# A change to a kernel

A Trainium2 kernel in Tile for eight cores. Each change is traced through the code before it is run; then its result is given, and at the end why.

## The inputs

From the reference program:

~~~python
kernel_name = 'mk_metaformer_d1_conv_nhwc256_r2_9c6d52'
~~~

The reference program's inputs, by name, type and shape, before any split over the cores:

~~~text
x: bfloat16 [1, 256, 64, 128]
L0_conv_protein_pair: bfloat16 [1, 256, 256, 64]
L0_conv_compound_pair: bfloat16 [1, 64, 64, 64]
L0_conv_z_mask: bfloat16 [1, 256, 64, 1]
L0_conv_ln_w: bfloat16 [128]
L0_conv_ln_b: bfloat16 [128]
L0_conv_lnc_w: bfloat16 [64]
L0_conv_lnc_b: bfloat16 [64]
L0_conv_gate_w: bfloat16 [128, 64]
L0_conv_gate_b: bfloat16 [64]
L0_conv_lin_w: bfloat16 [128, 64]
L0_conv_lin_b: bfloat16 [64]
L0_conv_eg_w: bfloat16 [128, 128]
L0_conv_eg_b: bfloat16 [128]
L0_conv_as_w: bfloat16 [64, 128]
L0_conv_as_b: bfloat16 [128]
L0_ffn_Wr: bfloat16 [128, 8]
L0_ffn_br: bfloat16 [8]
L0_ffn_ln_g: bfloat16 [8, 128]
L0_ffn_ln_b: bfloat16 [8, 128]
L0_ffn_W1: bfloat16 [8, 128, 512]
L0_ffn_b1: bfloat16 [8, 512]
L0_ffn_W2: bfloat16 [8, 512, 128]
L0_ffn_b2: bfloat16 [8, 128]
~~~

## The kernel

This version passes the check below.

~~~python
import concourse.bass as bass
import concourse.tile as tile
from concourse import mybir
from concourse.masks import make_identity
BF = mybir.dt.bfloat16
F32 = mybir.dt.float32
AF = mybir.ActivationFunctionType
OP = mybir.AluOpType
AX = mybir.AxisListType
CORES = ("core_a", "core_b", "hbm")
GROUPS = [list(range(8))]
I32 = mybir.dt.int32
C0 = 0.25
CAP = 64
def input_shard_spec():
    return {
        "x": (None, None, CORES, None),
        "L0_conv_z_mask": (None, None, CORES, None),
        "L0_conv_protein_pair": (None, None, None, CORES),
        "L0_conv_compound_pair": (None, None, None, CORES),
    }
def bc(ap, shape):
    return ap.to_broadcast(shape)
def kernel(tc, ins, outs):
    nc = tc.nc
    V, S, G, T, Y = nc.vector, nc.scalar, nc.gpsimd, nc.tensor, nc.sync
    out = outs[0]
    p = "L0_conv_"
    f = "L0_ffn_"
    ins = {k: v[tuple(slice(None) for _ in v.shape)] for k, v in ins.items()}
    x = ins["x"][0].rearrange("(h p) j d -> h p j d", p=128)
    with (
        tc.sbuf_pool(name="cst", bufs=1) as cst,
        tc.sbuf_pool(name="wk", bufs=2) as wk,
        tc.sbuf_pool(name="hb", bufs=3) as hb,
        tc.psum_pool(name="ps", bufs=2) as ps,
        tc.tile_pool(name="dr", bufs=1, space=bass.MemoryType.DRAM) as dr,
    ):
        xs = cst.tile([128, 2, 8, 128], BF, name="xs")
        pp = cst.tile([128, 2, 256, 8], BF, name="pp")
        w1r = cst.tile([128, 8, 512], BF, name="w1r")
        w2 = cst.tile([128, 8, 4, 128], BF, name="w2")
        vz = cst.tile([2, 128], BF, name="vz")
        wcat = cst.tile([128, 256], BF, name="wcat")
        bcat = cst.tile([1, 256], BF, name="bcat")
        msk = cst.tile([128, 2, 8], BF, name="msk")
        wr = cst.tile([128, 8], BF, name="wr")
        br = cst.tile([1, 8], BF, name="br")
        cp = cst.tile([64, 64, 8], BF, name="cp")
        vrow = cst.tile([18, 128], BF, name="vrow")
        asw = cst.tile([64, 128], BF, name="asw")
        asb = cst.tile([1, 128], BF, name="asb")
        b1 = cst.tile([1, 8, 512], BF, name="b1")
        b2d = cst.tile([128, 4, 128], BF, name="b2d")
        ident = cst.tile([128, 128], BF, name="ident")
        make_identity(nc, ident[:])
        G.dma_start(out=bcat[:, 0:64], in_=ins[p + "gate_b"].unsqueeze(0))
        G.dma_start(out=bcat[:, 64:192], in_=ins[p + "eg_b"].unsqueeze(0))
        G.dma_start(out=bcat[:, 192:256], in_=ins[p + "lin_b"].unsqueeze(0))
        G.dma_start(out=msk[:], in_=ins[p + "z_mask"][0].rearrange("(h p) j o -> p h (j o)", p=128))
        for h in range(2):
            Y.dma_start(out=xs[:, h], in_=x[h])
        S.dma_start(out=vz[0:1, :], in_=ins[p + "ln_w"].unsqueeze(0))
        S.dma_start(out=vz[1:2, :], in_=ins[p + "ln_b"].unsqueeze(0))
        S.dma_start(out=wcat[:, 0:64], in_=ins[p + "gate_w"])
        S.dma_start(out=wcat[:, 64:192], in_=ins[p + "eg_w"])
        S.dma_start(out=wcat[:, 192:256], in_=ins[p + "lin_w"])
        S.dma_start(out=wr[:], in_=ins[f + "Wr"])
        for h in range(2):
            Y.dma_start(out=pp[:, h], in_=ins[p + "protein_pair"][0, 128 * h:128 * h + 128])
        Y.dma_start(out=cp[:], in_=ins[p + "compound_pair"][0])
        Y.dma_start(out=w1r[:], in_=ins[f + "W1"].rearrange("e d h -> d e h"))
        Y.dma_start(out=w2[:].rearrange("k e c d -> k e (c d)"), in_=ins[f + "W2"].rearrange("e (k c) d -> k e (c d)", c=4))
        Y.dma_start(out=vrow[0:8, :], in_=ins[f + "ln_g"])
        Y.dma_start(out=vrow[8:16, :], in_=ins[f + "ln_b"])
        for k in range(2):
            Y.dma_start(out=vrow[16:17, 64 * k:64 * k + 64], in_=ins[p + "lnc_w"].unsqueeze(0))
            Y.dma_start(out=vrow[17:18, 64 * k:64 * k + 64], in_=ins[p + "lnc_b"].unsqueeze(0))
        Y.dma_start(out=asw[:], in_=ins[p + "as_w"])
        Y.dma_start(out=asb[:], in_=ins[p + "as_b"].unsqueeze(0))
        Y.dma_start(out=br[:], in_=ins[f + "br"].unsqueeze(0))
        Y.dma_start(out=b1[:].rearrange("p e h -> p (e h)"), in_=ins[f + "b1"].rearrange("e h -> (e h)").unsqueeze(0))
        S.preload_act_table(AF.Gelu)
        orow = cst.tile([1, 2, 128], BF, name="orow")
        V.memset(orow[:, 0], 1.0 / (128 * C0))
        V.memset(orow[:, 1], 1.0)
        c0 = cst.tile([128, 1], F32, name="c0")
        V.memset(c0[:], C0)
        ones = cst.tile([128, 128], BF, name="ones")
        G.memset(ones[:], 1.0)
        mh = cst.tile([128, 16], F32, name="mh")
        G.tensor_scalar(out=mh[:], in0=msk[:].rearrange("p h j -> p (h j)"), scalar1=0.5, scalar2=0.0, op0=OP.mult, op1=OP.add)
        mhx = cst.tile([128, 16, 64], BF, name="mhx")
        G.tensor_copy(out=mhx[:], in_=bc(mh[:].unsqueeze(2), [128, 16, 64]))
        G.memset(b2d[:], 0.0)
        for t in range(4):
            o = 64 * (t % 2) + 8 * t
            Y.dma_start(out=b2d[o:o + 8, t, :], in_=ins[f + "b2"])
        tag = cst.tile([128, 8, 8], I32, name="tag")
        G.iota(tag[:], pattern=[[0, 8], [-1, 8]], base=7, channel_multiplier=0)
        it = cst.tile([128, 64], F32, name="it")
        G.iota(it[:], pattern=[[1, 64]], base=-256, channel_multiplier=0, allow_small_or_imprecise_dtypes=True)
        islot = cst.tile([128, 64, 8], BF, name="islot")
        G.tensor_copy(out=islot[:], in_=bc(it[:].unsqueeze(2), [128, 64, 8]))
        pslot = cst.tile([128, 1], F32, name="pslot")
        for k in range(2):
            G.iota(pslot[64 * k:64 * k + 64, :], pattern=[[0, 1]], base=-256, channel_multiplier=1, allow_small_or_imprecise_dtypes=True)
        tri = cst.tile([128, 128], BF, name="tri")
        G.memset(tri[:], 1.0)
        G.affine_select(out=tri[:], in_=tri[:], pattern=[[1, 128]], compare_op=OP.is_gt, fill=0.0, base=0, channel_multiplier=-1)
        cpT = cst.tile([128, 4, 2, 64], BF, name="cpT")
        G.memset(cpT[:], 0.0)
        asd = cst.tile([128, 2, 128], BF, name="asd")
        G.memset(asd[:], 0.0)
        def tp_tile():
            return ps.tile([128, 1024], BF, tag="tp", name="tp")
        def tpf_tile():
            return ps.tile([128, 512], F32, tag="tp", name="tpf")
        def mm_tile():
            return ps.tile([128, 1024], F32, tag="mm", name="mm")
        def y_tile(dt=F32):
            return ps.tile([128, 512 if dt == F32 else 1024], dt, tag="y", name="y")
        def ln_chain(s, n, nt, specs, rs, nm):
            w = nt * len(specs)
            me, mo, qe, qo = s[:, :, 1], s[:, :, 4], s[:, :, 2], s[:, :, 5]
            d = wk.tile([128, nt], F32, tag=f"d{nt}", name="d")
            q = wk.tile([128, nt], F32, tag=f"q{nt}", name="q")
            v = wk.tile([128, w], F32, tag=f"v{w}", name="v")
            a = wk.tile([128, w], F32, tag=f"a{w}", name="a")
            L = []
            TT = lambda o, i0, i1, op: L.append(lambda: V.tensor_tensor(out=o, in0=i0, in1=i1, op=op))
            TS = lambda o, i0, s1, s2, op0, op1=OP.bypass: L.append(lambda: V.tensor_scalar(out=o, in0=i0, scalar1=s1, scalar2=s2, op0=op0, **({} if s2 is None else {"op1": op1})))
            ST = lambda o, i0, sc, i1, op0, op1: L.append(lambda: V.scalar_tensor_tensor(out=o, in0=i0, scalar=sc, in1=i1, op0=op0, op1=op1))
            TT(d[:], me, mo, OP.subtract)
            TT(q[:], qe, qo, OP.add)
            for k, (mul, eps) in enumerate(specs):
                sl = slice(nt * k, nt * k + nt)
                ST(v[:, sl], d[:], 0.25 * mul, d[:], OP.mult, OP.mult)
                TS(a[:, sl], q[:], mul / n, eps, OP.mult, OP.add)
            if nm is not None:
                TT(nm, me, mo, OP.add)
            TT(v[:], v[:], a[:], OP.add)
            if nm is not None:
                TS(nm, nm, -0.5, None, OP.mult)
            TS(rs.bitcast(I32), v[:].bitcast(I32), -0.5, float(0x5F3759DF), OP.mult, OP.add)
            TT(v[:], v[:], rs, OP.mult)
            ST(a[:], v[:], 0.5, rs, OP.mult, OP.mult)
            ST(rs, a[:], -1.5, rs, OP.add, OP.mult)
            ST(v[:], a[:], -1.5, v[:], OP.add, OP.mult)
            ST(a[:], v[:], 0.5, rs, OP.mult, OP.mult)
            ST(rs, a[:], -1.5, rs, OP.add, OP.mult)
            return L
        def run(*lists):
            lists = [list(l) for l in lists]
            while any(lists):
                for l in lists:
                    if l:
                        l.pop(0)()
        def fold_mat(eng, g, s, nm):
            mt = cst.tile([128, 128], BF, name=nm)
            eng.tensor_scalar(out=mt[:], in0=ident[:], scalar1=g, scalar2=s, op0=OP.mult, op1=OP.add)
            return mt
        st = cst.tile([128, 16, 6], F32, name="st")
        send1 = [cst.tile([128, 8, 8, 8], BF, name=f"send1_{h}") for h in range(2)]
        recv1 = [cst.tile([128, 8, 8, 8], BF, name=f"recv1_{h}") for h in range(2)]
        send2 = [cst.tile([128, 8, 8, 8], BF, name=f"send2_{h}") for h in range(2)]
        recv2 = [cst.tile([128, 8, 8, 8], BF, name=f"recv2_{h}") for h in range(2)]
        gm = cst.tile([128, 2, 8, 128], BF, name="gm")
        ppT = cst.tile([128, 8, 2, 256], BF, name="ppT")
        w1 = cst.tile([128, 8, 512], BF, name="w1")
        wz = cst.tile([128, 256], BF, name="wz")
        csb = cst.tile([128, 16], F32, name="csb")
        lgx = cst.tile([128, 2, 8, 8], F32, name="lgx")
        asbc = cst.tile([128, 128], BF, name="asbc")
        flat = lambda t: t[:].rearrange("p r a b -> p r (a b)")
        with (
            tc.collective(replica_groups=GROUPS, shared_outs=[t[:] for t in recv1 + recv2], sems=4) as cc,
            tc.manual_schedule(engines={mybir.EngineType.PE}),
        ):
            def send(k, dst, src):
                return cc.remote_dma_broadcast_einops(flat(dst), flat(src), remote_sem=cc.sems[k], rearrange="R p S f -> S p R f")
            vt = tp_tile()
            T.transpose(vt[:, 0:2], vz[:], ident[0:2, 0:2])
            vec = cst.tile([128, 2], F32, name="vecz")
            S.copy(out=vec[:], in_=vt[:, 0:2])
            sg = cst.tile([128, 2], F32, name="sgz")
            S.activation(out=sg[:, 0:1], in_=vec[:, 0:1], func=AF.Identity, scale=-1.0 / 128)
            S.activation(out=sg[:, 1:2], in_=vec[:, 1:2], func=AF.Identity, scale=1.0 / (128 * C0), bias=sg[:, 0:1])
            mz = cst.tile([128, 128], BF, name="mz")
            S.activation(out=mz[:], in_=ident[:], func=AF.Identity, scale=vec[:, 0:1], bias=sg[:, 1:2])
            rr, nms = [], []
            for h in range(2):
                for j in range(8):
                    V.bn_stats(out=st[:, h * 8 + j], in_=xs[:, h, j])
                nm = wk.tile([128, 8], F32, tag="nm8", name="nm")
                r = wk.tile([128, 8], F32, tag="r8", name="r")
                run(ln_chain(st[:, h * 8:h * 8 + 8], 128, 8, [(1.0 + 1e-5, 1e-11)], r[:], nm[:]))
                rr.append(r)
                nms.append(nm)
            xrs = []
            for h in range(2):
                xt = y_tile(BF)
                for j in range(8):
                    T.transpose(xt[:, 128 * j:128 * j + 128], xs[:, h, j], ident[:])
                xr = wk.tile([128, 1024], BF, tag="xr", name="xr")
                S.copy(out=xr[:], in_=xt[:])
                xrs.append(xr)
            m = mm_tile()
            T.matmul(m[:, 0:256], mz[:], wcat[:], start=True, stop=False)
            T.matmul(m[:, 0:256], orow[:, 0], bcat[:], start=False, stop=True)
            S.copy(out=wz[:], in_=m[:, 0:256])
            def pair_T(c):
                pt = y_tile(BF)
                ptv = pt[:].rearrange("p (c k i) -> p c k i", c=2, k=2)
                for k in range(2):
                    for kh in range(2):
                        for ih in range(2):
                            T.transpose(ptv[:, k, kh, 128 * ih:128 * ih + 128], pp[:, ih, 128 * kh:128 * kh + 128, c + k], ident[:])
                S.copy(out=ppT[:, c], in_=ptv[:, 0])
                V.tensor_copy(out=ppT[:, c + 1], in_=ptv[:, 1])
            pair_T(0)
            xTs = []
            def normalise(h):
                xh = wk.tile([128, 8, 128], BF, tag="xh", name="xh")
                for j in range(8):
                    (G if j in (2, 4, 7) else V).tensor_scalar(out=xh[:, j], in0=xs[:, h, j], scalar1=nms[h][:, j:j + 1], scalar2=rr[h][:, j:j + 1], op0=OP.add, op1=OP.mult)
                xt = tp_tile()
                xT = wk.tile([128, 1024], BF, tag="xT", name="xT")
                for j in range(8):
                    T.transpose(xt[:, 128 * j:128 * j + 128], xh[:, j], ident[:])
                S.activation(out=xT[:, 0:512], in_=xt[:, 0:512], func=AF.Identity, bias=c0[:], scale=1.0)
                V.tensor_scalar(out=xT[:, 512:1024], in0=xt[:, 512:1024], scalar1=C0, scalar2=None, op0=OP.add)
                xTs.append(xT)
            def gates_mm(h):
                ab = wk.tile([128, 8, 64], BF, tag="ab", name="ab")
                te = wk.tile([128, 8, 192], BF, tag="te", name="te")
                for q in range(2):
                    m = mm_tile()
                    mv = m[:].rearrange("p (t c) -> p t c", t=4)
                    for k in range(4):
                        j = 4 * q + k
                        T.matmul(mv[:, k], xTs[h][:, 128 * j:128 * j + 128], wz[:], start=True, stop=True)
                    js = slice(4 * q, 4 * q + 4)
                    S.activation(out=te[:, js], in_=mv[:, :, 0:192], func=AF.Tanh, scale=0.5)
                    V.scalar_tensor_tensor(out=ab[:, js], in0=te[:, js, 0:64], scalar=1.0, in1=mhx[:, 8 * h + 4 * q:8 * h + 4 * q + 4], op0=OP.add, op1=OP.mult)
                    V.tensor_tensor(out=send1[h][:, :, js, :].rearrange("p s j c -> p j s c"), in0=ab[:, js].rearrange("p j (s c) -> p j s c", s=8),
                                    in1=mv[:, :, 192:256].rearrange("p j (s c) -> p j s c", s=8), op=OP.mult)
                inc1.append(send(h, recv1[h], send1[h]))
                for j in range(8):
                    G.tensor_scalar(out=gm[:, h, j], in0=te[:, j, 64:192], scalar1=1.0, scalar2=mh[:, h * 8 + j:h * 8 + j + 1], op0=OP.add, op1=OP.mult)
            inc1 = []
            normalise(0)
            gates_mm(0)
            normalise(1)
            gates_mm(1)
            for h in range(2):
                cc.wait_inc(cc.sems[h], inc1[h], acquire=[recv1[h][:]])
            ct = y_tile(BF)
            for c in range(8):
                q, k = divmod(c, 2)
                T.transpose(ct[64 * k:64 * k + 64, 64 * q:64 * q + 64], cp[:, :, c], ident[0:64, 0:64])
            for k in range(2):
                V.tensor_copy(out=cpT[64 * k:64 * k + 64, :, k, :], in_=ct[64 * k:64 * k + 64, 0:256].rearrange("p (q j) -> p q j", q=4))
            for c in range(2, 8, 2):
                pair_T(c)
            vt = y_tile(BF)
            T.transpose(vt[:, 0:18], vrow[:], ident[0:18, 0:18])
            vec = cst.tile([128, 18], F32, name="vece")
            V.tensor_copy(out=vec[:], in_=vt[:, 0:18])
            sge = cst.tile([128, 8], F32, name="sge")
            se = cst.tile([128, 8], F32, name="se")
            V.tensor_scalar(out=sge[:], in0=vec[:, 0:8], scalar1=-1.0 / 128, scalar2=None, op0=OP.mult)
            V.scalar_tensor_tensor(out=se[:], in0=vec[:, 8:16], scalar=1.0 / (128 * C0), in1=sge[:], op0=OP.mult, op1=OP.add)
            mc = cst.tile([64, 128], BF, name="mc")
            lb = cst.tile([64, 128], BF, name="lb")
            for k in range(2):
                V.tensor_scalar(out=mc[:, 64 * k:64 * k + 64], in0=ident[0:64, 0:64], scalar1=-1.0 / 64, scalar2=vec[0:64, 16:17], op0=OP.add, op1=OP.mult)
            V.tensor_scalar(out=lb[:], in0=ones[0:64, :], scalar1=vec[0:64, 17:18], scalar2=None, op0=OP.mult)
            mes = [fold_mat(G, vec[:, e:e + 1], se[:, e:e + 1], f"me{e}") for e in range(8)]
            m = y_tile()
            for h in range(2):
                for j in range(8):
                    T.matmul(m[:, 64 * h + 8 * j:64 * h + 8 * j + 8], xrs[h][:, 128 * j:128 * j + 128], wr[:], start=True, stop=True)
            T.matmul(m[:, 128:136], ones[:], wr[:], start=True, stop=True)
            T.matmul(m[:, 136:144], orow[:, 1], br[:], start=True, stop=True)
            V.tensor_copy(out=lgx[:].rearrange("p h j e -> p (h j e)"), in_=m[:, 0:128])
            V.tensor_copy(out=csb[:], in_=m[:, 128:144])
            inc2 = []
            for ih in range(2):
                if ih == 1:
                    m = y_tile()
                    T.matmul(m[:, 0:128], mc[:], asw[:], start=True, stop=True)
                    T.matmul(m[:, 128:256], lb[:], asw[:], start=True, stop=False)
                    T.matmul(m[:, 128:256], orow[:, 1], asb[:], start=False, stop=True)
                    for k in range(2):
                        sl = slice(64 * k, 64 * k + 64)
                        S.copy(out=asd[sl, k], in_=m[sl, 0:128])
                    S.copy(out=asbc[:], in_=m[:, 128:256])
                at = tp_tile()
                for c in range(8):
                    q, k = divmod(c, 2)
                    T.transpose(at[64 * k:64 * k + 64, 128 * q:128 * q + 128],
                                recv1[ih][:, :, :, c].rearrange("p r j -> p (r j)"), ident[:])
                abT = wk.tile([128, 4, 128], BF, tag="abT", name="abT")
                S.copy(out=abT[:], in_=at[:, 0:512].rearrange("p (q i) -> p q i", q=4))
                bl = mm_tile()
                bv = bl[:, 0:512].rearrange("p (c j) -> p c j", c=8)
                for c in range(8):
                    for kh in range(2):
                        T.matmul(bv[:, c], ppT[:, c, kh, 128 * ih:128 * ih + 128],
                                 recv1[kh][:, :, :, c].rearrange("p r j -> p (r j)"), start=(c == 0 and kh == 0), stop=False, skip_group_check=True)
                for q in range(4):
                    last = T.matmul(bv[:, 2 * q:2 * q + 2], abT[:, q], cpT[:, q], start=False, stop=(q == 3), skip_group_check=True)
                src = bl[:, 0:512].rearrange("p (c r j) -> p r j c", c=8, r=8)
                V.tensor_copy(out=send2[ih][:, 0:4], in_=src[:, 0:4])
                S.copy(out=send2[ih][:, 4:8], in_=src[:, 4:8])
                inc2.append(send(2 + ih, recv2[ih], send2[ih]))
            for ih in range(2):
                cc.wait_inc(cc.sems[2 + ih], inc2[ih], acquire=[recv2[ih][:]])
        tt = cst.tile([128, 16, 128], F32, name="tt")
        xf = cst.tile([128, 16, 128], BF, name="xf")
        sel = cst.tile([128, 16, 8], BF, name="sel")
        pw = cst.tile([128, 4, 64], BF, name="pw")
        cmax = cst.tile([128, 4], BF, name="cmax")
        fin = cst.tile([128, 16, 128], BF, name="fin")
        st2 = cst.tile([128, 16, 6], F32, name="st2")
        st3 = cst.tile([128, 16, 6], F32, name="st3")
        rows = [dr.tile([64, 128], BF, name=f"rows{g}") for g in range(4)]
        xcs, pwts, mys = {}, {}, {}
        class unit:
            def __init__(self, t0, nt):
                self.t0, self.nt = t0, nt
                self.h, self.j0 = divmod(t0, 8)
                self.s2, self.s3 = st2[:, t0:t0 + nt], st3[:, t0:t0 + nt]
                w = lambda sh, tag, dt=F32: wk.tile([128] + sh, dt, tag=f"{tag}{nt}", name=tag)
                self.r, self.nm, self.r2, self.nr = w([nt], "r"), w([nt], "nm"), w([2 * nt], "r2"), w([nt], "nr")
                self.bl = w([nt, 64], "bl", BF)
                big = lambda t4, t8: wk.tile([128, nt, 128], BF, tag=t4 if nt == 4 else t8, name=t4)
                self.cu, self.cv, self.cT = big("cu4", "xh"), big("cv4", "xr"), big("cT4", "xT")
                self.lg, self.l2, self.mx, self.ms = w([nt, 8], "lg"), w([nt, 8], "l2"), w([nt, 8], "mx"), w([nt], "ms")
                self.ti = w([nt, 8], "ti", I32)
                self.m = {}
            def bn(self):
                return [lambda k=k: V.bn_stats(out=self.s2[:, k], in_=recv2[self.h][:, :, self.j0 + k, :]) for k in range(self.nt)]
            def c1(self):
                return ln_chain(self.s2, 64, self.nt, [(1.0, 1e-5)], self.r[:], None)
            def blc(self, k0, eng):
                (S.copy if eng is S else eng.tensor_copy)(out=self.bl[:, k0:k0 + 4].rearrange("p j (d c) -> p j d c", d=8),
                                                          in_=recv2[self.h][:, :, self.j0 + k0:self.j0 + k0 + 4, :].rearrange("p d j c -> p j d c"))
            def tr(self, k0):
                bt = tp_tile()
                for k in range(2):
                    T.transpose(bt[:, 128 * k:128 * k + 128], self.bl[:, k0 + 2 * k:k0 + 2 * k + 2].rearrange("p a b -> p (a b)"), ident[:])
                self.bT = wk.tile([128, 256], BF, tag="bT", name="bT")
                S.copy(out=self.bT[:], in_=bt[:, 0:256])
            def um(self, k0, ptile):
                m = self.m[k0] = ptile()
                for k in range(2):
                    T.matmul(m[:, 256 * k:256 * k + 256], self.bT[:, 128 * k:128 * k + 128], asd[:].rearrange("p a b -> p (a b)"), start=True, stop=True)
            def cus(self, k0):
                m = self.m[k0]
                return [lambda k=k: V.scalar_tensor_tensor(out=self.cu[:, k0 + k], in0=m[:, 128 * k:128 * k + 128], scalar=self.r[:, k0 + k:k0 + k + 1], in1=asbc[:], op0=OP.mult, op1=OP.add)
                        for k in range(4)]
            def cvs(self, k0, e0, e1):
                j = self.j0 + k0
                V.tensor_tensor(out=self.cv[:, k0:k0 + 4], in0=self.cu[:, k0:k0 + 4], in1=gm[:, self.h, j:j + 4], op=OP.mult)
                for k, eng in ((2, e1), (0, e0)):
                    eng.tensor_tensor(out=tt[:, self.t0 + k0 + k:self.t0 + k0 + k + 2], in0=self.cv[:, k0 + k:k0 + k + 2], in1=xs[:, self.h, j + k:j + k + 2], op=OP.add)
            def s3s(self, k0):
                return [lambda k=k: V.bn_stats(out=self.s3[:, k0 + k], in_=tt[:, self.t0 + k0 + k]) for k in range(4)]
            def c2(self):
                sh = [128, self.nt, 8]
                L = ln_chain(self.s3, 128, self.nt, [(1.0 + 1e-5, 1e-10), (1.0, 1e-5)], self.r2[:], self.nm[:])
                return L[:-2] + [lambda: V.tensor_tensor(out=self.l2[:], in0=bc(self.nm[:].unsqueeze(2), sh), in1=bc(csb[:, 0:8].unsqueeze(1), sh), op=OP.mult)] + L[-2:-1] + [
                    lambda: V.tensor_tensor(out=self.lg[:], in0=self.l2[:], in1=lgx[:, self.h, self.j0:self.j0 + self.nt], op=OP.add)] + L[-1:]
            def ct(self, k0, eng):
                ctp = tp_tile()
                for k in range(4):
                    T.transpose(ctp[:, 128 * k:128 * k + 128], self.cv[:, k0 + k], ident[:])
                (S.copy if eng is S else eng.tensor_copy)(out=self.cT[:, k0:k0 + 4], in_=ctp[:, 0:512].rearrange("p (k d) -> p k d", k=4))
            def mls(self, ptile):
                self.ml = ptile()
                for k in range(self.nt):
                    T.matmul(self.ml[:, 8 * k:8 * k + 8], self.cT[:, k], wr[:], start=True, stop=True)
            def nrs(self):
                V.tensor_tensor(out=self.nr[:], in0=self.nm[:], in1=self.r2[:, 0:self.nt], op=OP.mult)
            def xfs(self, engs):
                for k, eng in enumerate(engs):
                    o, i_ = xf[:, self.t0 + k], tt[:, self.t0 + k]
                    if eng is S:
                        S.activation(out=o, in_=i_, func=AF.Identity, scale=self.r2[:, k:k + 1], bias=self.nr[:, k:k + 1])
                    else:
                        eng.tensor_scalar(out=o, in0=i_, scalar1=self.nm[:, k:k + 1], scalar2=self.r2[:, k:k + 1], op0=OP.add, op1=OP.mult)
            def lgs(self):
                nt, lg, sh = self.nt, self.lg, [128, self.nt, 8]
                return [lambda: V.tensor_tensor(out=lg[:], in0=self.ml[:, 0:8 * nt].rearrange("p (j e) -> p j e", j=nt), in1=lg[:], op=OP.add),
                        lambda: V.tensor_tensor(out=lg[:], in0=lg[:], in1=bc(self.r2[:, nt:2 * nt].unsqueeze(2), sh), op=OP.mult),
                        lambda: V.tensor_tensor(out=lg[:], in0=lg[:], in1=bc(csb[:, 8:16].unsqueeze(1), sh), op=OP.add)]
            def top(self):
                nt, lg, ti, mx, sh = self.nt, self.lg, self.ti, self.mx, [128, self.nt, 8]
                lgi = lg[:].bitcast(I32)
                self.sl = sel[:, self.t0:self.t0 + nt]
                return [lambda: V.tensor_scalar(out=ti[:], in0=lgi, scalar1=31, scalar2=7, op0=OP.arith_shift_right, op1=OP.bitwise_and),
                        lambda: V.tensor_tensor(out=ti[:], in0=ti[:], in1=tag[:, 0:nt], op=OP.bitwise_xor),
                        lambda: V.scalar_tensor_tensor(out=lgi, in0=lgi, scalar=-8, in1=ti[:], op0=OP.bitwise_and, op1=OP.bitwise_or)] + [
                        lambda k=k: V.max(out=mx[:, k], in_=lg[:, k]) for k in range(nt)] + [
                        lambda: V.tensor_tensor(out=self.sl, in0=lg[:], in1=bc(mx[:, :, 1:2], sh), op=OP.is_ge)]
            def slots(self):
                nt, sl, g0, g1 = self.nt, self.sl, self.t0 // 4, (self.t0 + self.nt) // 4
                mp = tpf_tile()
                T.matmul(mp[:, 0:8 * nt], tri[:], sl.rearrange("p j e -> p (j e)"), start=True, stop=True)
                T.matmul(mp[:, 8 * nt:16 * nt], ones[:], sl.rearrange("p j e -> p (j e)"), start=True, stop=True)
                V.scalar_tensor_tensor(out=pw[:, g0:g1, 32:64], in0=sl.rearrange("p (g j) e -> p g (j e)", j=4), scalar=-256.0, in1=mp[:, 0:8 * nt].rearrange("p (g x) -> p g x", x=32), op0=OP.mult, op1=OP.add)
                return [lambda: V.tensor_reduce(out=cmax[:, g0:g0 + 1], in_=mp[:, 8 * nt:16 * nt], axis=AX.X, op=OP.max)]
            def weights(self):
                nt, sl, g0, g1, sh = self.nt, self.sl, self.t0 // 4, (self.t0 + self.nt) // 4, [128, self.nt, 8]
                return [lambda: V.tensor_tensor(out=self.ms[:], in0=self.mx[:, :, 0], in1=self.mx[:, :, 1], op=OP.add),
                        lambda: V.scalar_tensor_tensor(out=self.lg[:], in0=bc(self.ms[:].unsqueeze(2), sh), scalar=-0.5, in1=self.lg[:], op0=OP.mult, op1=OP.add)], [
                        lambda: S.activation(out=self.l2[:], in_=self.lg[:], func=AF.Tanh),
                        lambda: V.scalar_tensor_tensor(out=pw[:, g0:g1, 0:32], in0=self.l2[:].rearrange("p (g j) e -> p g (j e)", j=4), scalar=1.0, in1=sl.rearrange("p (g j) e -> p g (j e)", j=4), op0=OP.add, op1=OP.mult)]
        def onehots(g):
            xcs[g] = wk.tile([128, 8, 4, 64], BF, tag="xc", name="xc")
            pms = [wk.tile([128, 64, 8], BF, tag="pm", name="pm", bufs=4) for k in range(4)]
            return [lambda k=k: V.tensor_tensor(out=pms[k][:], in0=islot[:], in1=bc(pw[:, g, 32 + 8 * k:40 + 8 * k].unsqueeze(1), [128, 64, 8]), op=OP.is_equal) for k in range(4)], pms
        def gather(g, pms, k, m=None):
            m = tpf_tile()[:] if m is None else m
            T.matmul(m, xf[:, 4 * g + k], pms[k][:].rearrange("p s e -> p (s e)"), start=True, stop=True)
            o, i_ = xcs[g][:, :, k, :].rearrange("p e s -> p s e"), m.rearrange("p (s e) -> p s e", s=64)
            if k % 2 == 0:
                S.activation(out=o, in_=i_, func=AF.Identity, bias=c0[:], scale=1.0)
            else:
                V.tensor_scalar(out=o, in0=i_, scalar1=C0, scalar2=None, op0=OP.add)
        def back(g):
            wt = tp_tile()
            for k in range(2):
                T.transpose(wt[64 * k:64 * k + 64, 0:128], pw[:, g], ident[:])
            wgT = wk.tile([128, 128], BF, tag="wgT", name="wgT", bufs=3)
            V.tensor_copy(out=wgT[:], in_=wt[:, 0:128])
            Y.dma_start(out=rows[g][:], in_=wgT[0:64])
            pb = wk.tile([128, 4, 1024], BF, tag="pb", name="pb", bufs=1)
            rv_ = rows[g][:].rearrange("(w q r e) t -> r w q e t", w=2, q=2, r=2)
            for k in range(2):
                Y.dma_start(out=pb[64 * k:64 * k + 64], in_=bc(rv_[k].rearrange("w q e t -> (w q) (e t)").unsqueeze(0), [64, 4, 1024]))
            pwts[g] = wk.tile([128, 2, 8, 128], BF, tag="pwt", name="pwt"), wgT, pb
        def ways(g, engs):
            pwt, _, pb = pwts[g]
            pv = pwt[:].rearrange("p q e t -> p q (e t)")
            for k in range(2):
                V.tensor_scalar(out=pv[:, k], in0=pb[:, 2 + k], scalar1=pslot[:], scalar2=None, op0=OP.is_equal)
                engs[k].tensor_tensor(out=pv[:, k], in0=pv[:, k], in1=pb[:, k], op=OP.mult)
        steps = [(g, e) for g in range(4) for e in range(8)]
        hts, ysb = {}, {}
        def up(g, e):
            m = mm_tile()
            for c in range(4):
                T.matmul(m[:, 256 * c:256 * c + 256], w1[:, e, 128 * c:128 * c + 128], xcs[g][:, e].rearrange("p k s -> p (k s)"), start=True, stop=True)
            ht = hb.tile([128, 4, 256], BF, tag="ht", name="ht")
            hts[g, e] = ht
            S.activation(out=ht[:], in_=m[:].rearrange("p (c t) -> p c t", c=4), func=AF.Gelu)
        def down(g, e, y):
            ht = hts.pop((g, e))
            for q in range(2):
                o = y[:, 256 * (e % 2) + 128 * q:256 * (e % 2) + 128 * q + 128]
                for c in range(4):
                    T.matmul(o, ht[:, c, 128 * q:128 * q + 128], w2[:, e, c], start=(c == 0), stop=(c == 3))
        def combine(g, q0, nq, again):
            combine_mm(g, q0, nq, range(8), again)
            deliver(g, q0, nq, again)
        def combine_mm(g, q0, nq, es, again=False):
            pwt, wgT, _ = pwts[g]
            if es[0] == 0:
                mys[g, q0] = [tpf_tile() for r in range(2)]
            for e in es:
                for q in range(nq):
                    for r in range(2):
                        o = mys[g, q0][r][:, 128 * q:128 * q + 128]
                        sl = slice(64 * r, 64 * r + 64)
                        if e == 0 and not again:
                            T.matmul(o, wgT[sl], b2d[sl, 2 * (q0 + q) + r], start=(q == 0), stop=False, skip_group_check=True)
                        T.matmul(o, pwt[sl, q0 + q, e], ysb[g][sl, e, q0 + q], start=(again and e == 0 and q == 0), stop=(e == 7), skip_group_check=True)
        def deliver(g, q0, nq, again=False):
            nt = 2 * nq
            t0 = 4 * g + 2 * q0
            fv = fin[:, t0:t0 + nt]
            base = fv if again else tt[:, t0:t0 + nt]
            for r in range(2):
                V.scalar_tensor_tensor(out=fv.rearrange("p (q r) d -> p r q d", r=2)[:, r], in0=mys[g, 0][r][:, 128 * q0:128 * q0 + 128 * nq].rearrange("p (q d) -> p q d", q=nq), scalar=0.5,
                                       in1=base.rearrange("p (q r) d -> p r q d", r=2)[:, r], op0=OP.mult, op1=OP.add)
            every = wk.tile([128, 8, 128 * nt], BF, tag=f"every{nt}", name="every")
            with tc.collective(replica_groups=GROUPS, shared_outs=[every[:]], sems=1) as cc:
                (recv,) = cc.sems
                inc = cc.remote_dma_broadcast_einops(every[:], fv.rearrange("p j d -> p (j d)"), remote_sem=recv, repeat="R p f -> S p R f")
                cc.wait_inc(recv, inc, acquire=[every[:]])
            h, j0 = divmod(t0, 8)
            ov = out[0, 128 * h:128 * h + 128].rearrange("p (r j) d -> p r j d", r=8)
            Y.dma_start(out=ov[:, :, j0:j0 + nt, :], in_=every[:].rearrange("p r (j d) -> p r j d", j=nt))
        def fullest():
            call = wk.tile([128, 8, 2], BF, tag="call", name="call", bufs=1)
            cm = wk.tile([128, 2], BF, tag="cm", name="cm", bufs=1)
            V.tensor_reduce(out=cm[:], in_=bc(cmax[:, 0:3].unsqueeze(1), [128, 2, 3]), axis=AX.X, op=OP.max)
            with tc.collective(replica_groups=GROUPS, shared_outs=[call[:]], sems=1) as cc:
                (recv,) = cc.sems
                inc = cc.remote_dma_broadcast_einops(call[:], cm[:], remote_sem=recv, repeat="R p f -> S p R f")
                cc.wait_inc(recv, inc, acquire=[call[:]])
            return call
        def chip_max(call):
            big = wk.tile([128, 1], I32, tag="big", name="big", bufs=1)
            V.tensor_reduce(out=big[:], in_=call[:].rearrange("p r f -> p (r f)"), axis=AX.X, op=OP.max)
            return big
        def fold_w1(e):
            m = y_tile()
            T.matmul(m[:], mes[e][:], w1r[:, e], start=True, stop=False)
            T.matmul(m[:], orow[:, 0], b1[:, e], start=False, stop=True)
            S.copy(out=w1[:, e].rearrange("p (c k) -> p k c", c=4), in_=m[:].rearrange("p (k c) -> p k c", c=4))
        E = mybir.EngineType
        with tc.manual_schedule(engines={E.PE, E.DVE, E.Activation, E.Pool, E.SP}):
            u0, u1, u2 = unit(0, 4), unit(4, 4), unit(8, 8)
            with tc.issue_after(last.ins):
                for e in range(2):
                    fold_w1(e)
            u0.blc(0, G)
            u1.blc(0, G)
            run(u0.bn())
            run(u0.c1(), u1.bn())
            u0.tr(0)
            u0.um(0, mm_tile)
            run(u0.cus(0))
            u1.tr(0)
            u1.um(0, mm_tile)
            fold_w1(2)
            fold_w1(3)
            u0.cvs(0, V, G)
            u0.ct(0, S)
            u0.mls(tpf_tile)
            for e in range(4, 8):
                fold_w1(e)
            run(u0.s3s(0))
            run(u0.c2(), u1.c1())
            u0.nrs()
            u0.xfs([S] * 4)
            run(u0.lgs())
            run(u0.top(), u1.cus(0))
            cm = u0.slots()
            oh, pm = onehots(0)
            run(oh)
            gm0 = [mm_tile(), mm_tile()]
            u1.cvs(0, G, G)
            for k in range(4):
                gather(0, pm, k, gm0[k // 2][:, 512 * (k % 2):512 * (k % 2) + 512])
            u1.ct(0, V)
            wa0, wb0 = u0.weights()
            run(cm, wa0)
            st = {}
            def extra(n):
                if n == 0:
                    run(u1.s3s(0))
                    u2.blc(0, G)
                    u2.blc(4, G)
                    run(u1.c2(), u2.bn())
                    run(wb0)
                elif n == 1:
                    u1.mls(tpf_tile)
                    run(u1.lgs())
                    u1.xfs([G, V, G, V])
                    run(u1.top(), u2.c1())
                elif n == 2:
                    u2.tr(0)
                    st["wa"], st["wb"] = u1.weights()
                    run(st["wa"])
                elif n == 3:
                    cm = u1.slots()
                    oh, st[1] = onehots(1)
                    run(oh)
                    run(cm)
                    run(st["wb"])
                    back(0)
                elif n == 4:
                    for k in range(2):
                        gather(1, st[1], k)
                    u2.um(0, tpf_tile)
                elif n == 5:
                    for k in range(2, 4):
                        gather(1, st[1], k)
                    run(u2.cus(0))
                    u2.tr(4)
                elif n == 6:
                    u2.um(4, tpf_tile)
                    u2.cvs(0, G, G)
                    run(u2.cus(4))
                elif n == 7:
                    u2.cvs(4, G, V)
                    u2.ct(0, V)
                    run(u2.s3s(0))
                elif n == 8:
                    u2.ct(4, V)
                    run(u2.s3s(4))
                    run(u2.c2())
                elif n == 9:
                    u2.mls(tpf_tile)
                    u2.xfs([V, G] * 4)
                    run(u2.lgs())
                    run(u2.top())
                elif n == 10:
                    wa, st["wb"] = u2.weights()
                    run(wa)
                elif n == 11:
                    cm = u2.slots()
                    oh, st[2] = onehots(2)
                    run(oh)
                    run(cm)
                elif n == 12:
                    run(st["wb"])
                    for k in range(2):
                        gather(2, st[2], k)
                    ways(0, (V, V))
                    back(1)
                elif n == 13:
                    for k in range(2, 4):
                        gather(2, st[2], k)
                    st["call"] = fullest()
                elif n == 14:
                    combine(0, 0, 2, False)
                elif n == 15:
                    oh, st[3] = onehots(3)
                    run(oh)
                    ways(1, (V, V))
                    back(2)
                elif n == 17:
                    for k in range(2):
                        gather(3, st[3], k)
                elif n == 18:
                    for k in range(2, 4):
                        gather(3, st[3], k)
                    st["big"] = chip_max(st["call"])
                elif n == 20:
                    ways(2, (V, V))
                    back(3)
                elif n == 21:
                    combine(1, 0, 2, False)
                elif n == 24:
                    ways(3, (V, V))
                elif n == 26:
                    combine(2, 0, 2, False)
                elif n in (28, 30):
                    combine_mm(3, 0, 2, range(n - 28, n - 26))
            up(*steps[0])
            for n, (g, e) in enumerate(steps):
                if e == 0:
                    ysb[g] = wk.tile([128, 8, 2, 128], BF, tag="ysb", name="ysb")
                if n + 1 < len(steps):
                    up(*steps[n + 1])
                extra(n)
                if e % 2 == 0:
                    y = y_tile()
                down(g, e, y)
                if e % 2:
                    ev = ysb[g][:, e - 1:e + 1].rearrange("p e q d -> p (e q d)")
                    if n == 31:
                        S.copy(out=ev[:, 0:256], in_=y[:, 0:256])
                        V.tensor_copy(out=ev[:, 256:512], in_=y[:, 256:512])
                    elif g < 2:
                        S.copy(out=ev, in_=y[:])
                    else:
                        V.tensor_copy(out=ev, in_=y[:])
            combine_mm(3, 0, 2, range(4, 8))
            deliver(3, 0, 1)
            deliver(3, 1, 1)
            rv = nc.values_load(st["big"][0:1, 0:1], min_val=0, max_val=128)
        with tc.If(rv > CAP):
            V.tensor_scalar(out=islot[:], in0=islot[:], scalar1=64.0, scalar2=None, op0=OP.add)
            V.tensor_scalar(out=pslot[:], in0=pslot[:], scalar1=64.0, scalar2=None, op0=OP.add)
            for g in range(4):
                oh, pm = onehots(g)
                run(oh)
                for k in range(4):
                    gather(g, pm, k)
                back(g)
                ways(g, (V, V))
                ysb[g] = wk.tile([128, 8, 2, 128], BF, tag="ysb", name="ysb")
                for e in range(8):
                    if e % 2 == 0:
                        y = y_tile()
                    up(g, e)
                    down(g, e, y)
                    if e % 2:
                        S.copy(out=ysb[g][:, e - 1:e + 1].rearrange("p e q d -> p (e q d)"), in_=y[:])
                combine(g, 0, 2, True)
~~~

## The check

Each version is built for the chip and then run in the instruction-level simulator with its race detector on. The run must end, and the outputs must be finite and agree with the reference within bounds. A version can fail by a data race, a semaphore race, a deadlock, NaN or inf, wrong values, a read of memory that it has not written, or a refusal by the build. The simulator fills memory that was never written with NaN and refuses most reads of bytes that still belong to an earlier tile. Tile gives a tile its slot at its first write; tiles of one tag take their slots in the order in which the code first writes them, while other ready work may be reordered; a deadlock over slots is found when the kernel is built. The race detector takes semaphore waits and drains, with what follows from them, as order. Queue order serves between TensorE's matmuls and transposes, except in the row-tile case below; on another engine it does not order a compute instruction's write after an earlier compute instruction's read, whatever the distance. It also counts as data races, when nothing orders them, two engines on one PSUM bank and 32-partition quadrant, reads included; two matmuls from different row tiles of one tiling mode into one bank and quadrant; and two Pool instructions in which different Q7 cores both read or both write the same 16 partitions, the cores being counted from each operand's start partition. A wait on an engine's compute instruction covers its earlier compute instructions. Most reads of SBUF or PSUM bytes last written under another tensor's name are refused, padding included.

## Change 1, to the kernel above

~~~diff
--- before.py
+++ after.py
@@ -550,108 +550,63 @@
             u1.ct(0, V)
             wa0, wb0 = u0.weights()
             run(cm, wa0)
-            st = {}
-            def extra(n):
-                if n == 0:
-                    run(u1.s3s(0))
-                    u2.blc(0, G)
-                    u2.blc(4, G)
-                    run(u1.c2(), u2.bn())
-                    run(wb0)
-                elif n == 1:
-                    u1.mls(tpf_tile)
-                    run(u1.lgs())
-                    u1.xfs([G, V, G, V])
-                    run(u1.top(), u2.c1())
-                elif n == 2:
-                    u2.tr(0)
-                    st["wa"], st["wb"] = u1.weights()
-                    run(st["wa"])
-                elif n == 3:
-                    cm = u1.slots()
-                    oh, st[1] = onehots(1)
-                    run(oh)
-                    run(cm)
-                    run(st["wb"])
-                    back(0)
-                elif n == 4:
-                    for k in range(2):
-                        gather(1, st[1], k)
-                    u2.um(0, tpf_tile)
-                elif n == 5:
-                    for k in range(2, 4):
-                        gather(1, st[1], k)
-                    run(u2.cus(0))
-                    u2.tr(4)
-                elif n == 6:
-                    u2.um(4, tpf_tile)
-                    u2.cvs(0, G, G)
-                    run(u2.cus(4))
-                elif n == 7:
-                    u2.cvs(4, G, V)
-                    u2.ct(0, V)
-                    run(u2.s3s(0))
-                elif n == 8:
-                    u2.ct(4, V)
-                    run(u2.s3s(4))
-                    run(u2.c2())
-                elif n == 9:
-                    u2.mls(tpf_tile)
-                    u2.xfs([V, G] * 4)
-                    run(u2.lgs())
-                    run(u2.top())
-                elif n == 10:
-                    wa, st["wb"] = u2.weights()
-                    run(wa)
-                elif n == 11:
-                    cm = u2.slots()
-                    oh, st[2] = onehots(2)
-                    run(oh)
-                    run(cm)
-                elif n == 12:
-                    run(st["wb"])
-                    for k in range(2):
-                        gather(2, st[2], k)
-                    ways(0, (V, V))
-                    back(1)
-                elif n == 13:
-                    for k in range(2, 4):
-                        gather(2, st[2], k)
-                    st["call"] = fullest()
-                elif n == 14:
-                    combine(0, 0, 2, False)
-                elif n == 15:
-                    oh, st[3] = onehots(3)
-                    run(oh)
-                    ways(1, (V, V))
-                    back(2)
-                elif n == 17:
-                    for k in range(2):
-                        gather(3, st[3], k)
-                elif n == 18:
-                    for k in range(2, 4):
-                        gather(3, st[3], k)
-                    st["big"] = chip_max(st["call"])
-                elif n == 20:
-                    ways(2, (V, V))
-                    back(3)
-                elif n == 21:
-                    combine(1, 0, 2, False)
-                elif n == 24:
-                    ways(3, (V, V))
-                elif n == 26:
-                    combine(2, 0, 2, False)
-                elif n in (28, 30):
-                    combine_mm(3, 0, 2, range(n - 28, n - 26))
+        def chain_rest(u, xe, e2):
+            for k0 in range(0, u.nt, 4):
+                run(u.s3s(k0))
+            run(u.c2())
+            u.xfs(xe)
+        def route(u):
+            u.mls(tpf_tile)
+            run(u.lgs())
+            run(u.top())
+            cm = u.slots()
+            wa, wb = u.weights()
+            run(wa, cm)
+            run(wb)
+        def dispatch(g):
+            oh, pm = onehots(g)
+            for k in range(4):
+                oh[k]()
+                gather(g, pm, k)
+        chain_rest(u1, [G, V, G, V], None)
+        route(u1)
+        dispatch(1)
+        with tc.manual_schedule(engines={E.SP}):
+            run(wb0)
             up(*steps[0])
             for n, (g, e) in enumerate(steps):
                 if e == 0:
                     ysb[g] = wk.tile([128, 8, 2, 128], BF, tag="ysb", name="ysb")
+                if (g, e) == (0, 1):
+                    back(0)
+                    u2.blc(0, G)
+                    u2.blc(4, G)
+                    run(u2.bn())
+                    run(u2.c1())
+                    for k0 in (0, 4):
+                        u2.tr(k0)
+                        u2.um(k0, tpf_tile)
+                        run(u2.cus(k0))
+                        u2.cvs(k0, G, G)
+                        u2.ct(k0, V)
+                    chain_rest(u2, [V, G] * 4, None)
+                if (g, e) == (0, 5):
+                    route(u2)
+                if (g, e) in ((0, 6), (1, 6), (2, 2)):
+                    ways(g, (V, V))
+                    back(g + 1)
+                if (g, e) == (3, 2):
+                    ways(3, (V, V))
+                if (g, e) in ((1, 2), (2, 1)):
+                    dispatch(g + 1)
+                if (g, e) == (1, 4):
+                    call = fullest()
+                if (g, e) == (2, 4):
+                    big = chip_max(call)
+                if e % 2 == 0:
+                    y = y_tile()
                 if n + 1 < len(steps):
                     up(*steps[n + 1])
-                extra(n)
-                if e % 2 == 0:
-                    y = y_tile()
                 down(g, e, y)
                 if e % 2:
                     ev = ysb[g][:, e - 1:e + 1].rearrange("p e q d -> p (e q d)")
@@ -662,10 +617,13 @@
                         S.copy(out=ev, in_=y[:])
                     else:
                         V.tensor_copy(out=ev, in_=y[:])
-            combine_mm(3, 0, 2, range(4, 8))
+                if e == 1 and g > 0:
+                    combine(g - 1, 0, 2, False)
+                if g == 3 and e % 2:
+                    combine_mm(3, 0, 2, range(e - 1, e + 1))
             deliver(3, 0, 1)
             deliver(3, 1, 1)
-            rv = nc.values_load(st["big"][0:1, 0:1], min_val=0, max_val=128)
+            rv = nc.values_load(big[0:1, 0:1], min_val=0, max_val=128)
         with tc.If(rv > CAP):
             V.tensor_scalar(out=islot[:], in0=islot[:], scalar1=64.0, scalar2=None, op0=OP.add)
             V.tensor_scalar(out=pslot[:], in0=pslot[:], scalar1=64.0, scalar2=None, op0=OP.add)
~~~

### Trace

1. The hunks in order.
   - Hunk 1a removes `st = {}` and `extra(n)`, which placed the work of units u1 and u2, `back`, `ways`, `combine`, `fullest` and `chip_max` on numbered steps.
   - Hunk 1b adds `chain_rest`, `route` and `dispatch` at eight spaces. This closes the five-engine `manual_schedule` block after `run(cm, wa0)`. The helpers run for u1 and group 1 outside any manual schedule. Touched: tag `tp`, `xf`, `sel`, `pw`, `cmax`, `xc`, `pm`.
   - Hunk 1c opens `tc.manual_schedule(engines={E.SP})`, a sibling of the earlier block, around the step loop. Calls are placed by `(g, e)`. Touched: tags `pwt`, `pb`, `wgT`, `ysb`, PSUM tags `tp`, `mm`, `y`, and the DRAM `rows`.
   - Hunk 2 moves `combine` to after `down` at `e == 1` and runs `combine_mm(3, ...)` in pairs at odd `e` of group 3. `rv` now loads from `big`.

2. Names. `st` is no longer rebound to a dict; nothing after uses `st["..."]`, because `call` and `big` are plain locals. `big` is assigned at (2, 4), before `nc.values_load(big[0:1, 0:1], ...)`. The parameter `e2` is unused. `wb0` comes from `wa0, wb0 = u0.weights()`, still printed. Closed.

3. u1 before the loop. `u1.cvs(0, G, G)` and `u1.ct(0, V)` stay in the earlier block, so `tt[:, 4:8]` and `cT` are written. `chain_rest` does `s3s(0)` (writes `st3`), then `c2()`, which fills `nm`, `r2`, `lg`, then `xfs([G, V, G, V])`. Only the S branch of `xfs` reads `self.nr`, so the missing `nrs` for u1 does no harm. `route(u1)` runs `mls`, `lgs`, `top`, `slots`, `weights` in dependency order, and `dispatch(1)` reads `pw[:, 1, 32:64]` and `xf[:, 4:8]`. All are written. Closed.

4. u2. At (0, 1): `blc`, `bn`, `c1`, then for k0 = 0 and 4 `tr`, `um`, `cus`, `cvs`, `ct`, then `chain_rest`. `cus` reads `self.r` from `c1`, which is run before. `route(u2)` at (0, 5) writes `pw[:, 2:4]` and `cmax[:, 2:3]` (g0 = 2). `fullest()` at (1, 4) reads `cmax[:, 0:3]`: columns 0, 1, 2 all written. `xfs([V, G] * 4)` again takes no S branch. Closed.

5. Dispatch against `up`. `dispatch(2)` at (1, 2), n = 10; `up(2, 0)` is issued at n = 15. `dispatch(3)` at (2, 1), n = 17; `up(3, 0)` is issued at n = 23. Tag `xc` has two slots: `xcs[2]` needs `xcs[0]`, whose last reader `up(0, 7)` is issued at n = 6; `xcs[3]` needs `xcs[1]`, last read by `up(1, 7)` at n = 14. Closed.

6. `back`, `pb` and `wgT`. `back(0)` at (0, 1). Then (0, 6): `ways(0)`, `back(1)`; (1, 6): `ways(1)`, `back(2)`; (2, 2): `ways(2)`, `back(3)`; (3, 2): `ways(3)`. With `pb` at bufs=1, each `ways(g)` reads `pb` before the next `back` fills it. `back(2)` reads `pw[:, 2]`, complete since (0, 5). `wgT` has three slots: `wgT` of group 3 is written at n = 18 and reuses that of group 0, read last by `combine(0)` at (1, 1), n = 9. No cycle.

7. `ysb` with two slots. `ysb[2]` is first written at (2, 1), and `ysb[0]` is last read by `combine(0)` at n = 9. `ysb[3]` is first written at (3, 1), and `ysb[1]` is last read by `combine(1)` at n = 17. No cycle.

8. PSUM tag `tp`, two one-bank slots. `combine_mm` takes both for `mys`. At n = 25 `combine(2)` takes and, in `deliver`, releases them; then `mys[3, 0]` takes both until the end. Does any later step in the loop need `tp`? After n = 25 `ways(3)`, `up` (`mm`), `down` (`y`), the copies out of `y`, the later `combine_mm(3, ...)` calls (on the `mys[3, 0]` already held) and the deliveries run; none take a new `tp` tile. No deadlock there. `y` has two slots and each pair is copied out at odd `e`. `mm` is consumed by the Gelu of each `up`. Closed.

9. Does every `combine_mm` find its weights in `pwt`? The tile is made in `back`: `pwts[g] = wk.tile([128, 2, 8, 128], BF, tag="pwt", name="pwt"), wgT, pb`, which writes nothing to it. The only writes are in `ways`: `V.tensor_scalar(out=pv[:, k], ...)` and the following multiply.
   - `combine(0)` at (1, 1), n = 9: `ways(0)` at n = 6. Written.
   - `combine(1)` at (2, 1), n = 17: `ways(1)` at n = 14. Written.
   - `combine(2)` at (3, 1), n = 25: `ways(2)` at n = 18. Written.
   - `combine_mm(3, ...)`: the guard is `if g == 3 and e % 2`, so the first trip is (3, 1), n = 25, with `range(0, 2)`. `ways(3)` is under `(g, e) == (3, 2)`, n = 26.

10. Following n = 25 by hand: `es[0] == 0`, so `mys[3, 0]` is made. For e = 0, q = 0, r = 0 the bias matmul reads `wgT[sl]`, written at n = 18. Next comes `T.matmul(o, pwt[sl, q0 + q, e], ysb[g][sl, e, q0 + q], ...)` with `pwt[0:64, 0, 0]` of group 3. No instruction traced so far has written that tile. All eight products of e = 0 and 1 do the same.

11. Could the scheduler rescue it by moving `ways(3)` ahead? Dependencies are recorded as the code traces accesses. The matmul is traced first, so the later write is a write after read and must follow it. With PE and DVE free in this block, other ready work may be reordered, but not this pair. The order is fixed on every schedule.

12. What does the read meet? A slot is assigned at first write, and group 3's `pwt` has had none. The two slots of the tag carried groups 0 and 2, and 1. Whatever address the read resolves to holds an older group's bytes or none belonging to this tile. How the builder words that is not printed; in substance the read has no writer. The later trips (3, 3), (3, 5) and (3, 7) follow `ways(3)` and are sound.

13. Fallback and tail. `deliver(3, 0, 1)` and `deliver(3, 1, 1)` read `mys[3, 0]` after e = 7 is accumulated at (3, 7). The `tc.If` body calls `ways(g)` before `combine(g, ...)`, in the right order. No further fault.

14. Weighing. Slot rotation, routing and the fullest count close. The one certain fault is at step (3, 1): `combine_mm(3, 0, 2, range(0, 2))` consumes group 3's `pwt` one step before `ways(3)` first writes it. It occurs on every schedule. The forecast is a failure by a read of a tile that has not been written; a stop in the build over the unplaced tile is the lesser possibility.

Verdict before the run: it reads memory that it has not written, or goes out of bounds (chance of passing: 4 in 100).

### Result

The version read memory that it had not written, or went out of bounds.

~~~text
concourse.bass_interp.WorkerFailure: Worker process crashed during simulation: 1 (exit code 1), 2 (exit code 1), 3 (exit code 1), 5 (exit code 1), 6 (exit code 1), 8 (exit code 1)
Worker 1 raised RuntimeError: Attempt to read data for sbuf tensor pwt_1536 (id: 221) accessed memory that's potentially conflicting with
- pwt_1173 (line 444, id: 187)
(The other workers' errors are in this exception's `raised`, and on stderr.)
~~~

## Trying a fix

Steps 9 and 10 found this fault. Message tile `pwt_1536` is likely group 3's; `pwt_1173` (line 444, id 187), likely group 1's, still owns the bytes. `ways(3)` must precede the first `combine_mm(3, ...)`; (3, 0) does this and keeps the paired products.

~~~diff
--- before.py
+++ after.py
@@ -596,5 +596,5 @@
                     ways(g, (V, V))
                     back(g + 1)
-                if (g, e) == (3, 2):
+                if (g, e) == (3, 0):
                     ways(3, (V, V))
                 if (g, e) in ((1, 2), (2, 1)):
~~~

At (3, 0) `ways(3)` writes both halves of the tile before all four `combine_mm(3, ...)` calls. Its `pb` was filled by `back(3)` at (2, 2), and the slot of group 1 was last read by `combine(1)` at (2, 1). No tile or PSUM slot is added. The remaining risk is a hidden fault in the freely scheduled collectives or deliveries, which is small beside the closed ordering. Chance of passing: 88 in 100.

The patched version passed the check.

The run confirms that the patched version passes the check; it was not run on a chip. The patch cures the fault: the weights of group 3 are now written before the first product that reads them. It gives up only the later placement of `ways(3, (V, V))`, by two steps. A call at (3, 1) would also come before that step's `combine_mm`, but no run tested it.

## Why change 1 failed

By the check's stated rule a tile gets its slot at its first write. Change 1 puts the first `combine_mm(3, ...)` at (3, 1) and `ways(3)`, the only writer of group 3's `pwt`, at (3, 2), so the read comes before any write of its tile. Here it met bytes that an earlier `pwt` tile still owned. Before the change `extra(24)` ran `ways(3, (V, V))`, and group 3's products began at `extra(28)`.

A chip would be harmed (not run): the code itself puts the reads before the writes, so the products for experts 0 and 1 of group 3 would use stale weights and go into the output.

The trace in hindsight. The forecast before the first run was right. Steps 9 and 10 decided it, by setting n = 25 for the first `combine_mm(3, ...)` against n = 26 for `ways(3)`. The eight products of step 10 recount as 2 experts × 2 values of `q` × 2 values of `r`.

Step 12 left the builder's wording open, and step 14 kept a stop in the build as a lesser chance; the result settles both, since the simulator refused the read. The patched version's pass also bears out the closings on slot rotation and routing, for the check only.

To carry over. When a consumer is moved or split so that its first piece runs earlier, list for each tile it reads the step at which the part read is written, and compare it with the first new read; the call that names a tile writes nothing.
